# Loading the padded key tile kZ in two half-tile steps, with the score matmuls waiting per half

A Trainium2 kernel in raw Bass, reviewed for correctness before it was run.

## The reference

~~~python
import numpy as np
import jax
import jax.numpy as jnp
def _softmax(x, axis=-1):
    return jax.nn.softmax(x, axis=axis)
def _gelu(x):
    return jax.nn.gelu(x, approximate=True)
def _silu(x):
    return jax.nn.silu(x)
def _sigmoid(x):
    return jax.nn.sigmoid(x)
def _layernorm(x, axis=-1, eps=1e-05):
    m = jnp.mean(x, axis=axis, keepdims=True)
    v = jnp.var(x, axis=axis, keepdims=True)
    return (x - m) / jnp.sqrt(v + eps)
def _scatter_add(tgt, idx, src, axis=0):
    return tgt.at[idx].add(src)
def _segment_sum(src, seg, n):
    return jax.ops.segment_sum(src, seg, n)
kernel_name = 'mk_vit_tower_cls_d1_tok_img1024_r4_d450f7'
def setup_inputs(seed: int=0):
    np.random.seed(seed)
    _w = jnp.asarray
    def _rec_inputs():
        import jax
        import jax.numpy as jnp
        _rk = jax.random.key(seed)
        x = -0.00016672 + 0.999947 * jax.random.normal(jax.random.fold_in(_rk, 1), (128, 3, 224, 224), jnp.float32)
        cls_tok = 0.02 * jax.random.normal(jax.random.fold_in(_rk, 5), (1, 1, 256), jnp.float32)
        return (x, cls_tok)
    x, cls_tok = _rec_inputs()
    def _L0_tok_setup():
        import jax, jax.numpy as jnp
        import numpy as np
        PATCH = 16
        key = jax.random.key(seed)
        k1, k2, k3 = jax.random.split(key, 3)
        B, C, H, Wd = (64, 3, 96, 96)
        patch_dim = C * PATCH * PATCH
        embed_dim = 256
        x = jax.random.normal(k1, (B, C, H, Wd), dtype=jnp.float32)
        W = jax.random.normal(k2, (embed_dim, patch_dim), dtype=jnp.float32) * patch_dim ** (-0.5)
        b = jax.random.normal(k3, (embed_dim,), dtype=jnp.float32) * 0.01
        return {'x': x, 'W': W, 'b': b}
    _L0_tok_all = _L0_tok_setup()
    _L0_tok_in = {k: v for k, v in _L0_tok_all.items() if k in ('W', 'b')}
    del _L0_tok_all
    def _L0_attn_setup():
        import jax, jax.numpy as jnp
        import numpy as np
        B, T, D = (2, 512, 256)
        H = 16
        HD = D // H
        DL = 128
        NR = 64
        EPS = 1.1920929e-07
        def _rms_norm(x, w):
            ms = jnp.mean(jnp.square(x), axis=-1, keepdims=True)
            return x * jax.lax.rsqrt(ms + EPS) * w
        key = jax.random.key(seed)
        ks = jax.random.split(key, 10)
        s = 0.02
        return {'x': jax.random.normal(ks[0], (B, T, D), dtype=jnp.float32), 'W_DQ': jax.random.normal(ks[1], (DL, HD), dtype=jnp.float32) * s, 'W_UQ': jax.random.normal(ks[2], (HD, DL), dtype=jnp.float32) * s, 'W_DKV': jax.random.normal(ks[3], (2 * DL, HD), dtype=jnp.float32) * s, 'W_UKV': jax.random.normal(ks[4], (2 * HD, 2 * DL), dtype=jnp.float32) * s, 'W_QR': jax.random.normal(ks[5], (NR, HD), dtype=jnp.float32) * s, 'W_KR': jax.random.normal(ks[6], (NR, HD), dtype=jnp.float32) * s, 'W_O': jax.random.normal(ks[7], (HD, HD), dtype=jnp.float32) * s, 'q_norm_w': jnp.ones((HD,), dtype=jnp.float32), 'k_norm_w': jnp.ones((HD,), dtype=jnp.float32)}
    _L0_attn_all = _L0_attn_setup()
    _L0_attn_in = {k: v for k, v in _L0_attn_all.items() if k in ('W_DQ', 'W_UQ', 'W_DKV', 'W_UKV', 'W_QR', 'W_KR', 'W_O', 'q_norm_w', 'k_norm_w')}
    del _L0_attn_all
    def _L0_ffn_setup():
        import jax, jax.numpy as jnp
        import numpy as np
        B, S, DIM = (4, 1024, 256)
        BASE_COUPLING = 0.1
        NUM_CYCLES = 3
        def _gelu(x):
            return jax.nn.gelu(x, approximate=False)
        def _coupling_net(h, w1, b1, w2, b2, w3, b3, w4, b4):
            h = _gelu(h @ w1 + b1)
            h = _gelu(h @ w2 + b2)
            h = _gelu(h @ w3 + b3)
            return jax.nn.sigmoid(h @ w4 + b4)
        def _global_net(h, w1, b1, w2, b2, w3, b3):
            h = _gelu(h @ w1 + b1)
            h = _gelu(h @ w2 + b2)
            return jax.nn.sigmoid(h @ w3 + b3)
        def _twist(x):
            o_r, o_i, p_r, p_i = jnp.split(x, 4, axis=-1)
            return jnp.concatenate([p_r, -p_i, -o_r, o_i], axis=-1)
        key = jax.random.key(seed)
        ks = jax.random.split(key, 9)
        d = DIM
        def w(k, fan_in, fan_out):
            return jax.random.normal(k, (fan_in, fan_out), dtype=jnp.float32) / np.sqrt(fan_in).astype(np.float32)
        inp = {'x': jax.random.normal(ks[0], (B, S, d), dtype=jnp.float32)}
        cn_dims = [(d, d), (d, d // 2), (d // 2, d // 4), (d // 4, 1)]
        for i, (a, b) in enumerate(cn_dims):
            inp[f'cn_w{i + 1}'] = w(ks[1 + i], a, b)
            inp[f'cn_b{i + 1}'] = jnp.zeros((b,), dtype=jnp.float32)
        gc_dims = [(d, d // 2), (d // 2, d // 4), (d // 4, 1)]
        for i, (a, b) in enumerate(gc_dims):
            inp[f'gc_w{i + 1}'] = w(ks[5 + i], a, b)
            inp[f'gc_b{i + 1}'] = jnp.zeros((b,), dtype=jnp.float32)
        inp['adaptive_range'] = jnp.full((1,), 0.2, dtype=jnp.float32)
        return inp
    _L0_ffn_all = _L0_ffn_setup()
    _L0_ffn_in = {k: v for k, v in _L0_ffn_all.items() if k in ('cn_w1', 'cn_b1', 'cn_w2', 'cn_b2', 'cn_w3', 'cn_b3', 'cn_w4', 'cn_b4', 'gc_w1', 'gc_b1', 'gc_w2', 'gc_b2', 'gc_w3', 'gc_b3', 'adaptive_range')}
    del _L0_ffn_all
    return {'x': x, 'cls_tok': cls_tok, 'L0_tok_W': _L0_tok_in['W'], 'L0_tok_b': _L0_tok_in['b'], 'L0_attn_W_DQ': _L0_attn_in['W_DQ'], 'L0_attn_W_UQ': _L0_attn_in['W_UQ'], 'L0_attn_W_DKV': _L0_attn_in['W_DKV'], 'L0_attn_W_UKV': _L0_attn_in['W_UKV'], 'L0_attn_W_QR': _L0_attn_in['W_QR'], 'L0_attn_W_KR': _L0_attn_in['W_KR'], 'L0_attn_W_O': _L0_attn_in['W_O'], 'L0_attn_q_norm_w': _L0_attn_in['q_norm_w'], 'L0_attn_k_norm_w': _L0_attn_in['k_norm_w'], 'L0_ffn_cn_w1': _L0_ffn_in['cn_w1'], 'L0_ffn_cn_b1': _L0_ffn_in['cn_b1'], 'L0_ffn_cn_w2': _L0_ffn_in['cn_w2'], 'L0_ffn_cn_b2': _L0_ffn_in['cn_b2'], 'L0_ffn_cn_w3': _L0_ffn_in['cn_w3'], 'L0_ffn_cn_b3': _L0_ffn_in['cn_b3'], 'L0_ffn_cn_w4': _L0_ffn_in['cn_w4'], 'L0_ffn_cn_b4': _L0_ffn_in['cn_b4'], 'L0_ffn_gc_w1': _L0_ffn_in['gc_w1'], 'L0_ffn_gc_b1': _L0_ffn_in['gc_b1'], 'L0_ffn_gc_w2': _L0_ffn_in['gc_w2'], 'L0_ffn_gc_b2': _L0_ffn_in['gc_b2'], 'L0_ffn_gc_w3': _L0_ffn_in['gc_w3'], 'L0_ffn_gc_b3': _L0_ffn_in['gc_b3'], 'L0_ffn_adaptive_range': _L0_ffn_in['adaptive_range']}
def reference(x, cls_tok, L0_tok_W, L0_tok_b, L0_attn_W_DQ, L0_attn_W_UQ, L0_attn_W_DKV, L0_attn_W_UKV, L0_attn_W_QR, L0_attn_W_KR, L0_attn_W_O, L0_attn_q_norm_w, L0_attn_k_norm_w, L0_ffn_cn_w1, L0_ffn_cn_b1, L0_ffn_cn_w2, L0_ffn_cn_b2, L0_ffn_cn_w3, L0_ffn_cn_b3, L0_ffn_cn_w4, L0_ffn_cn_b4, L0_ffn_gc_w1, L0_ffn_gc_b1, L0_ffn_gc_w2, L0_ffn_gc_b2, L0_ffn_gc_w3, L0_ffn_gc_b3, L0_ffn_adaptive_range):
    import jax
    import jax.numpy as jnp
    def _L0_tok_ref(x, W, b):
        import jax, jax.numpy as jnp
        import numpy as np
        PATCH = 16
        B, C, H, Wd = x.shape
        ph = pw = PATCH
        gh, gw = (H // ph, Wd // pw)
        patches = x.reshape(B, C, gh, ph, gw, pw)
        patches = patches.transpose(0, 2, 4, 1, 3, 5).reshape(B, gh * gw, C * ph * pw)
        out = jnp.einsum('bnp,dp->bnd', patches, W) + b
        return out
    def _L0_attn_ref(x, W_DQ, W_UQ, W_DKV, W_UKV, W_QR, W_KR, W_O, q_norm_w, k_norm_w):
        import jax, jax.numpy as jnp
        import numpy as np
        B, T, D = (2, 512, 256)
        H = 16
        HD = D // H
        DL = 128
        NR = 64
        EPS = 1.1920929e-07
        def _rms_norm(x, w):
            ms = jnp.mean(jnp.square(x), axis=-1, keepdims=True)
            return x * jax.lax.rsqrt(ms + EPS) * w
        b, t, d = x.shape
        scale = HD ** (-0.5)
        xh = x.reshape(b, t, H, HD).transpose(0, 2, 1, 3)
        c_q = jnp.einsum('bhtd,ld->bhtl', xh, W_DQ)
        q_c = jnp.einsum('bhtl,dl->bhtd', c_q, W_UQ)
        q_c_norm = _rms_norm(q_c, q_norm_w)
        q_r = jnp.einsum('bhtd,rd->bhtr', q_c_norm, W_QR)
        q = jnp.concatenate([q_c_norm, q_r], axis=-1)
        c_kv = jnp.einsum('bhtd,ld->bhtl', xh, W_DKV)
        kv = jnp.einsum('bhtl,dl->bhtd', c_kv, W_UKV)
        k_c, v_c = (kv[..., :HD], kv[..., HD:])
        k_c_norm = _rms_norm(k_c, k_norm_w)
        k_r = jnp.einsum('bhtd,rd->bhtr', xh, W_KR)
        k = jnp.concatenate([k_c_norm, k_r], axis=-1)
        scores = jnp.einsum('bhqd,bhkd->bhqk', q, k) * scale
        causal = jnp.triu(jnp.full((t, t), -jnp.inf, dtype=scores.dtype), k=1)
        attn = jax.nn.softmax(scores + causal, axis=-1)
        ctx = jnp.einsum('bhqk,bhkd->bhqd', attn, v_c)
        out = jnp.einsum('bhtd,od->bhto', ctx, W_O)
        return out.transpose(0, 2, 1, 3).reshape(b, t, d)
    def _L0_ffn_ref(x, cn_w1, cn_b1, cn_w2, cn_b2, cn_w3, cn_b3, cn_w4, cn_b4, gc_w1, gc_b1, gc_w2, gc_b2, gc_w3, gc_b3, adaptive_range):
        import jax, jax.numpy as jnp
        import numpy as np
        B, S, DIM = (4, 1024, 256)
        BASE_COUPLING = 0.1
        NUM_CYCLES = 3
        def _gelu(x):
            return jax.nn.gelu(x, approximate=False)
        def _coupling_net(h, w1, b1, w2, b2, w3, b3, w4, b4):
            h = _gelu(h @ w1 + b1)
            h = _gelu(h @ w2 + b2)
            h = _gelu(h @ w3 + b3)
            return jax.nn.sigmoid(h @ w4 + b4)
        def _global_net(h, w1, b1, w2, b2, w3, b3):
            h = _gelu(h @ w1 + b1)
            h = _gelu(h @ w2 + b2)
            return jax.nn.sigmoid(h @ w3 + b3)
        def _twist(x):
            o_r, o_i, p_r, p_i = jnp.split(x, 4, axis=-1)
            return jnp.concatenate([p_r, -p_i, -o_r, o_i], axis=-1)
        global_context = x.mean(axis=1, keepdims=True)
        gf = _global_net(global_context, gc_w1, gc_b1, gc_w2, gc_b2, gc_w3, gc_b3)
        out = x
        for _ in range(NUM_CYCLES):
            tf = _coupling_net(out, cn_w1, cn_b1, cn_w2, cn_b2, cn_w3, cn_b3, cn_w4, cn_b4)
            combined = 0.7 * gf + 0.3 * tf
            coupling = BASE_COUPLING + adaptive_range * (combined - 0.5) * 2.0
            out = out + coupling * _twist(out)
        return out
    h = _L0_tok_ref(x, L0_tok_W, L0_tok_b)
    h = jnp.concatenate([jnp.broadcast_to(cls_tok, (h.shape[0], 1, h.shape[2])), h], axis=1)
    h = h + _L0_attn_ref(_layernorm(h, axis=-1), L0_attn_W_DQ, L0_attn_W_UQ, L0_attn_W_DKV, L0_attn_W_UKV, L0_attn_W_QR, L0_attn_W_KR, L0_attn_W_O, L0_attn_q_norm_w, L0_attn_k_norm_w)
    h = h + _L0_ffn_ref(_layernorm(h, axis=-1), L0_ffn_cn_w1, L0_ffn_cn_b1, L0_ffn_cn_w2, L0_ffn_cn_b2, L0_ffn_cn_w3, L0_ffn_cn_b3, L0_ffn_cn_w4, L0_ffn_cn_b4, L0_ffn_gc_w1, L0_ffn_gc_b1, L0_ffn_gc_w2, L0_ffn_gc_b2, L0_ffn_gc_w3, L0_ffn_gc_b3, L0_ffn_adaptive_range)
    return h
_drawn_inputs = setup_inputs
def setup_inputs(seed=0):
    import zlib
    import numpy as np
    out = dict(_drawn_inputs(seed))
    spreads = {'L0_attn_q_norm_w': (1.0, 0.6),
     'L0_attn_k_norm_w': (1.0, 0.6),
     'L0_ffn_cn_b1': (0.0, 2.0),
     'L0_ffn_cn_b2': (0.0, 2.0),
     'L0_ffn_cn_b3': (0.0, 2.0),
     'L0_ffn_gc_b1': (0.0, 0.8),
     'L0_ffn_gc_b2': (0.0, 0.8)}
    factors = {'L0_tok_b': 5.527,
     'L0_attn_W_DQ': 8.0,
     'L0_attn_W_UQ': 8.0,
     'L0_attn_W_DKV': 8.0,
     'L0_attn_W_UKV': 8.0,
     'L0_attn_W_QR': 8.0,
     'L0_attn_W_KR': 8.0,
     'L0_attn_W_O': 8.0,
     'L0_ffn_cn_w1': 7.329,
     'L0_ffn_cn_w2': 7.463,
     'L0_ffn_cn_w3': 5.973,
     'L0_ffn_cn_w4': 7.032,
     'L0_ffn_gc_w1': 8.0,
     'L0_ffn_gc_w2': 8.0,
     'L0_ffn_gc_w3': 5.735}
    for name, (base, spread) in spreads.items():
        noise = np.random.default_rng([zlib.crc32(name.encode()), seed]).standard_normal(out[name].shape)
        drawn = base * np.exp(spread * noise) if base else spread * noise
        out[name] = jnp.asarray(drawn.astype(out[name].dtype))
    for name, factor in factors.items():
        out[name] = (out[name] * factor).astype(out[name].dtype)
    return out
~~~

## The kernel before

This version passed the check below.

Parts that the change does not touch are left out, as marked.

~~~python
from contextlib import ExitStack
import concourse.bass as bass
from concourse import mybir
F32 = mybir.dt.float32
BF16 = mybir.dt.bfloat16
F32R = mybir.dt.float32r
ALU = mybir.AluOpType
ACT = mybir.ActivationFunctionType
AX = mybir.AxisListType
P = 128
D = 256
FT = D // P
H = 16
HD = D // H
SLOT = 32
HG = H // 4
LN_EPS = 1e-5
RMS_EPS = 1.1920929e-07
NEG = -1e30
CYCLES = 3
LN_EXP_SET = 6
Q, K, V, R = range(4)
def build(nc, a, out):
    B, _, KT, NP = a["x"].shape
    T = NP + 1
    TS = [P, T - P]
    T1 = TS[1]
    TE = T + T % 2
    E1 = TE - P
    DL = a["wdq"].shape[0]
    NR = a["wqr"].shape[0]
# ... lines 32 to 34 left out
    h1_dram = nc.dram_tensor("h1_scratch", (B, T, D), F32, kind="Internal").ap()
    ctx = ExitStack()
    with ctx:
        def sb(name, shape, dt=F32):
            return ctx.enter_context(nc.sbuf_tensor(name, shape, dt))
        def sem(name):
            return ctx.enter_context(nc.semaphore(name))
        ps = ctx.enter_context(nc.psum_tensor("ps", [P, 8, 512], F32))
# ... lines 43 to 110 left out
        with ExitStack() as first:
            def sb0(name, shape, dt=F32):
                return first.enter_context(nc.sbuf_tensor(name, shape, dt))
            q2 = sb0("q2", [P, 2, H, 4, HD], F32R)
            k2 = sb0("k2", [P, 2, H, 4, HD], F32R)
            qT = sb0("qT", [P, H // 2, TE], F32R)
            kT = sb0("kT", [P, H // 2, TE], F32R)
            qZ = sb0("qZ", [P, 2, H // 2, TE], F32R)
            kZ = sb0("kZ", [P, 2, H // 2, TE], F32R)
            mxP = sb0("mxP", [P, 2, TE], F32R)
        hl = sb("hl", [P, 2, 2, 2, D])
# ... lines 122 to 126 left out
        X = sb("X", [P, 2, 3, FT, N2])
# ... lines 128 to 139 left out
        SB, SA, TT, TK, W = (1, 2), 0, (3, 4), 5, (6, 7)
        SETS = ((SB[0], SB[1], SA), (TT[0], TT[1], TK))
        KB = (TT[0], TT[1], TK, SB[0])
        QB = (SB[1], SA, TT[0], TT[1])
        HB = (SB[1], SA)
        CB = (TK, SB[0])
# ... lines 146 to 157 left out
        ve_done = sem("ve_done")
        rstd_done = sem("rstd_done")
        hn_ready = sem("hn_ready")
        hnT_done = sem("hnT_transposed")
        hnT_ready = sem("hnT_ready")
        qkv_done = sem("qkv_done")
        qkv_ready = sem("qkv_ready")
        sq_ready = sem("sq_ready")
        ss_ready = sem("ss_ready")
        ls_ready = sem("log_ready")
        rs_ready = sem("rs_ready")
        xh_ready = sem("xh_ready")
        y2_ready = sem("y2_ready")
        y2x_ready = sem("y2x_ready")
        rms_ready = sem("rms_ready")
        qk_normed = sem("qk_normed")
        kw_done = sem("kw_done")
        q_high = sem("q_high_parts")
        k_high = sem("k_high_parts")
        q2_ready = sem("q2_ready")
        k2_ready = sem("k2_ready")
        mxP_ready = sem("mxP_ready")
        k_ready = sem("k_ready")
        qk_transposed = sem("qk_transposed")
        qT_ready = sem("qT_ready")
        kT_ready = sem("kT_ready")
        qZ_loaded = sem("q_padded")
        kZ_loaded = sem("k_padded")
        s_done = sem("scores_done")
        s_max = sem("scores_max")
        mx_transposed = sem("mx_transposed")
        t_done = sem("scoresT_done")
        e_done = sem("exp_done")
        m_done = sem("masked")
        pv_done = sem("pv_done")
        ctx0_ready = sem("ctx0_ready")
        ctx1_ready = sem("ctx1_ready")
        ctx_transposed = sem("ctx_transposed")
        rden_done = sem("rden_done")
        att_ready = sem("att_ready")
        h1_ready = sem("h1_ready")
        pool_waits = sem("pool_waits")
        dve_waits = sem("dve_waits")
        def two(name):
            return [sem(f"{name}_c{c}") for c in range(2)]
        hl_loaded, hk_loaded, out_stored = two("hl_loaded"), two("hk_loaded"), two("out_stored")
        bn2_done, mv2_ready, ve2_done, rstd2_done, hn2_ready = (
            two("bn2"), two("mv2"), two("ve2"), two("rstd2"), two("hn2"))
        x_done, x_ready, gsum_ready = two("x_transposed"), two("x_ready"), two("gsum_ready")
        g_done, g_ready, alpha_ready = two("g_done"), two("g_ready"), two("alpha_ready")
        l_done, l_ready = two("layer_done"), two("layer_ready")
        base_ready, u0_ready, u1_ready = two("base_ready"), two("u0_ready"), two("u1_ready")
        x0_new, x1_new = two("x0_new"), two("x1_new")
        y_done, y_ready = two("y_transposed"), two("y_ready")
        PAIRS = B // 4
        def pairs(eng, body):
            if PAIRS == 1:
                body(0, False, False)
            else:
                body(0, False, True)
                if PAIRS > 2:
                    with eng.Fori(1, PAIRS - 1) as i:
                        body(i, True, True)
                body(PAIRS - 1, True, False)
        def state(cyc):
            return 2 - cyc % 2 if cyc else 0
        block = ctx.enter_context(nc.Block())
        small_w = [
            (w_tok[:], a["w_tok"]),
            (tok_add[:, 0, :], a["tok_b"].partition_broadcast(P)),
            (tok_add[:, 1, :], a["tok_b"].partition_broadcast(P)),
            (wk_row[:], a["wk"].partition_broadcast(P)),
            (wq_row[:], a["wq"].partition_broadcast(P)),
            (wdq[:], a["wdq"]), (wuqT[:], a["wuqT"]), (wdkv[:], a["wdkv"]), (wukvT[:], a["wukvT"]),
            (wqr[:], a["wqr"]), (wkr[:], a["wkr"]), (woT[:], a["woT"]),
            (cn_w1[:], a["cn_w1"].rearrange("(t p) m -> p t m", p=P)),
            (cn_w2[:], a["cn_w2"].rearrange("(t p) m -> p t m", p=P)),
            (cn_w3[:], a["cn_w3"]), (cn_w4[:], a["cn_w4"]),
            (cn_b1[:], a["cn_b1"]),
            (cn_b2[:], a["cn_b2"].rearrange("(p o) -> p o", o=1)),
            (cn_b3[:], a["cn_b3"].rearrange("(p o) -> p o", o=1)),
            (cn_b4[:, 0:1], a["cn_b4"].partition_broadcast(P)),
            (gc_w1[:], a["gc_w1"].rearrange("(t p) m -> p t m", p=P)),
            (gc_w2[:], a["gc_w2"]), (gc_w3[:], a["gc_w3"]),
            (gc_b1[:], a["gc_b1"].rearrange("(p o) -> p o", o=1)),
            (gc_b2[:], a["gc_b2"].rearrange("(p o) -> p o", o=1)),
            (gc_b3[:, 0:1], a["gc_b3"].partition_broadcast(P)),
            (ar[:], a["ar"].partition_broadcast(P)),
        ]
        N_CV = 19
        N_W = 16 * (len(small_w) + 1)
        def images(step):
            step(-1, 3, False, False, True)
            step(0, 0, False, True, True)
            step(1, 1, True, True, True)
            step(2, 2, True, True, True)
        def more_images(eng, step):
            with eng.Fori(0, (B - 4) // 4) as i:
                for r in range(4):
                    step(i * 4 + 3 + r, (3 + r) % 4, True, True, True)
            step(B - 1, 3, True, True, False)
            step(B, 0, True, False, False)
            step(B + 1, 1, False, False, False)
        def later(m, n):
            return not isinstance(m, int) or m >= n
        @block.sync
        def _(sp):
            for dst, src in small_w:
                sp.dma_start(dst, src).then_inc(s_w, 16)
            sp.wait_ge(s_w, N_W - 16)
            sp.dma_start(tok_add[0:1, 0, :], a["cls"]).then_inc(s_w, 16)
            def load_x(m, par):
                sp.dma_start(xb[:, par, :, 1:T], a["x"][m]).then_inc(x_loaded[par], 16)
            def store_h1(m, par):
                sp.wait_ge(h1_ready, m * 2 + 1)
                sp.dma_start(h1_dram[m, 0:P, :], h1[:, par, 0, :]).then_inc(h1_stored[par], 16)
                sp.wait_ge(h1_ready, m * 2 + 2)
                sp.dma_start(h1_dram[m, P:T, :], h1[0:T1, par, 1, :]).then_inc(h1_stored[par], 16)
            load_x(0, 0)
            load_x(1, 1)
            sp.wait_ge(s_cv, 1)
            sp.wait_ge(s_pwc, 5)
            for n in range(8):
                sp.dma_start(w_qkv[HD * n:HD * n + HD, :, n, :], small[:, :, :]).then_inc(s_blk, 16)
            sp.wait_ge(s_cv, N_CV)
            def pad(dst, src, s):
                for c in range(2):
                    rows = slice(c * P // 2, c * P // 2 + P // 2)
                    sp.dma_start(dst[rows, c, :, :].bitcast(F32), src[rows, :, :].bitcast(F32)).then_inc(s, 16)
            def step(n, r, old, new, nxt):
                par = r % 2
                if later(n, 2):
                    store_h1(n - 2, par)
                if new:
                    sp.wait_ge(kT_ready, n * 4 + 4)
                    pad(kZ, kT, kZ_loaded)
                    sp.wait_ge(qT_ready, n * 4 + 4)
                    pad(qZ, qT, qZ_loaded)
                if nxt and not (isinstance(n, int) and n + 3 >= B):
                    sp.wait_ge(tok_done, n * 2 + 4)
                    load_x(n + 3, 1 - par)
            images(step)
            with sp.Fori(0, (B - 8) // 4) as i:
                for r in range(4):
                    step(i * 4 + 3 + r, (3 + r) % 4, True, True, True)
            for n in range(B - 5, B + 2):
                step(n, n % 4, n <= B, n < B, n < B - 1)
            for par in range(2):
                sp.wait_ge(h1_stored[par], 16 * B + 1)
            def load2(dst, i, c, s):
                for t in range(2):
                    src = h1_dram[:, t * P:t * P + TS[t], :].rearrange("(g n) p d -> g p n d", n=2)
                    sp.dma_start(dst[0:TS[t], c, t, :, :], src[i * 2 + c]).then_inc(s[c], 16)
            for c in range(2):
                load2(hl, 0, c, hl_loaded)
                load2(hk, 0, c, hk_loaded)
            def store_out(i, c):
                for t in range(2):
                    sp.wait_ge(y_ready[c], i * 2 + t + 1)
                    dst = out[:, t * P:t * P + TS[t], :].rearrange("(g n) p d -> g p n d", n=2)
                    sp.dma_start(dst[i * 2 + c], hk[0:TS[t], c, t, :, :]).then_inc(out_stored[c], 16)
            def next_hl(i):
                for c in range(2):
                    sp.wait_ge(hn2_ready[c], i * 4)
                    load2(hl, i, c, hl_loaded)
            def store_and_next_hk(i):
                for c in range(2):
                    store_out(i, c)
                    sp.wait_ge(out_stored[c], i * 32 + 32)
                    load2(hk, i + 1, c, hk_loaded)
            if PAIRS > 1:
                next_hl(1)
                if PAIRS > 2:
                    with sp.Fori(0, PAIRS - 2) as i:
                        next_hl(i + 2)
                        store_and_next_hk(i)
                store_and_next_hk(PAIRS - 2)
            for c in range(2):
                store_out(PAIRS - 1, c)
            for c in range(2):
                sp.wait_ge(out_stored[c], 32 * PAIRS)
        @block.gpsimd
        def _(pool):
            g = nc.gpsimd
            g.memset(ident[:], 0.0).then_inc(s_cp, 1)
            g.memset(mask0[:], 0.0).then_inc(s_cp, 1)
            g.memset(mask1[:], 0.0).then_inc(s_cp, 1)
            g.memset(sign[:], 1.0).then_inc(s_cp, 1)
            g.memset(power[:], -0.5).then_inc(s_cp, 1)
            g.memset(rms_eps[:], RMS_EPS).then_inc(s_cp, 1)
            for par in range(2):
                g.memset(ve[:, par, :], 0.0).then_inc(h1_stored[par], 1)
            pool.wait_ge(s_cp, 6)
            g.affine_select(out=ident[:], in_=ident[:], compare_op=ALU.not_equal, fill=1.0, base=0,
                            pattern=[[-1, P]], channel_multiplier=1).then_inc(s_cp, 1)
            g.affine_select(out=mask0[:], in_=mask0[:], compare_op=ALU.is_ge, fill=NEG, base=0,
                            pattern=[[0, 4], [-1, P]], channel_multiplier=1).then_inc(s_cp, 1)
            g.affine_select(out=mask1[:], in_=mask1[:], compare_op=ALU.is_ge, fill=NEG, base=0,
                            pattern=[[0, 2], [-1, E1]], channel_multiplier=1).then_inc(s_cp, 1)
            g.affine_select(out=sign[:], in_=sign[:], compare_op=ALU.is_ge, fill=-1.0, base=P // 2 - 1,
                            pattern=[[0, 1]], channel_multiplier=-1).then_inc(s_cp, 1)
            def wait(semaphore, value):
                pool.wait_ge(semaphore, value).then_inc(pool_waits, 1)
            def norm(m, t):
                M = TS[t]
                n = m * 2 + t + 1
                wait(mv_ready, n)
                g.tensor_scalar(ve[:M, t, :], mv[:M, t, 1:2], LN_EPS, None, ALU.add).then_inc(ve_done, 1)
                pool.wait_ge(ve_done, n)
                g.tensor_tensor(rstd[:M, t, :], ve[:M, t, :], power[:M, 0:1], ALU.pow).then_inc(rstd_done, 1)
            def select(m, i):
                wait(e_done, m * 12 + 3 * i + 2)
                v = p0[:, i, :, 0:P]
                g.affine_select(out=v, in_=v, compare_op=ALU.is_ge, fill=0.0, base=0,
                                pattern=[[0, HG], [1, P]], channel_multiplier=-1).then_inc(m_done, 1)
                wait(e_done, m * 12 + 3 * i + 3)
                v = p1[:T1, i, :, :]
                g.affine_select(out=v, in_=v, compare_op=ALU.is_ge, fill=0.0, base=0,
                                pattern=[[0, HG], [1, T1]], channel_multiplier=-1).then_inc(m_done, 1)
            def residual(m, r):
                for t in range(2):
                    M = TS[t]
                    pool.wait_ge(att_ready, m * 2 + t + 1)
                    if later(m, 2):
                        pool.wait_ge(h1_stored[r % 2], m * 16 - 16 * (r % 2) + 1)
                    g.tensor_tensor(h1[:M, r % 2, t, :], h[:M, r, t, :], att[:M, t, :], ALU.add)\
                     .then_inc(h1_ready, 1)
            def step(n, r, old, new, nxt):
                if later(n, 2):
                    residual(n - 2, (r + 2) % 4)
                if old:
                    select(n - 1, 0)
                    select(n - 1, 1)
                if nxt:
                    norm(n + 1, 0)
                if old:
                    select(n - 1, 2)
                    select(n - 1, 3)
                if nxt:
                    norm(n + 1, 1)
            pool.wait_ge(s_w, N_W)
            images(step)
            more_images(pool, step)
            def norm2(i, c):
                wait(mv2_ready[c], i * 4 + 4)
                g.tensor_scalar(ve2[:, c, :], mv2[:, c, :, 1], LN_EPS, None, ALU.add).then_inc(ve2_done[c], 1)
                pool.wait_ge(ve2_done[c], i + 1)
                g.tensor_tensor(rstd2[:, c, :], ve2[:, c, :], power[:, 0:4], ALU.pow).then_inc(rstd2_done[c], 1)
            with pool.Fori(0, PAIRS) as i:
                for c in range(2):
                    norm2(i, c)
        @block.scalar
        def _(act):
            s = nc.scalar
            def copy(o, i_):
                return s.activation(o, i_, ACT.Copy)
            def exps(m, i):
                b0, b1, b2 = SETS[1 - i % 2]
                for jj in range(2):
                    act.wait_ge(t_done, m * 12 + 3 * i + jj + 1)
                    s.activation(p0[:, i, 2 * jj:2 * jj + 2, :],
                                 ps[:, (b0, b1)[jj], 0:2 * TE].rearrange("p (a b) -> p a b", b=TE)[:, :, 0:T],
                                 ACT.Exp).then_inc(e_done, 1)
# ... lines 421 to 428 left out
            def qkv_copy(m, par, t, f):
                M = TS[t]
# ... lines 431 to 434 left out
            def rms(m, t):
                M = TS[t]
# ... lines 437 to 442 left out
            def q_high_part(m, par, t):
                M = TS[t]
# ... lines 445 to 447 left out
            def kT_copy(m, b):
                act.wait_ge(qk_transposed, m * 8 + b + 1)
                copy(kT[:, 2 * b:2 * b + 2, :], ps[:, KB[b], 0:2 * TE].rearrange("p (a b) -> p a b", b=TE))\
                    .then_inc(kT_ready, 1)
            def qT_copy(m, b):
                act.wait_ge(qk_transposed, m * 8 + 4 + b + 1)
                copy(qT[:, 2 * b:2 * b + 2, :], ps[:, QB[b], 0:2 * TE].rearrange("p (a b) -> p a b", b=TE))\
                    .then_inc(qT_ready, 1)
            def step(n, r, old, new, nxt):
# ... lines 457 to 562 left out
        def _(dve):
# ... lines 564 to 567 left out
            v.memset(mxP[:].bitcast(F32), 0.0).then_inc(s_cv, 1)
            v.memset(qZ[:].bitcast(F32), 0.0).then_inc(s_cv, 1)
            v.memset(kZ[:].bitcast(F32), 0.0).then_inc(s_cv, 1)
            v.memset(q2[:].bitcast(F32), 0.0).then_inc(s_cv, 1)
            v.memset(k2[:].bitcast(F32), 0.0).then_inc(s_cv, 1)
# ... lines 573 to 598 left out
            def embed(m, par, t):
                M = TS[t]
# ... lines 601 to 605 left out
            def stats(m, par, t):
                M = TS[t]
# ... lines 608 to 612 left out
            def hn_apply(m, par, t):
                M = TS[t]
# ... lines 615 to 622 left out
            def rms_sum(m, t):
                M = TS[t]
# ... lines 625 to 627 left out
            def rms_mul(m, par, t):
                M = TS[t]
# ... lines 630 to 646 left out
            def k_sum(m, par, t):
                M = TS[t]
# ... lines 649 to 661 left out
            def q_low_part(m, par, t):
                M = TS[t]
# ... lines 664 to 670 left out
            def attend(m):
                for t in range(2):
                    M = TS[t]
# ... lines 674 to 729 left out
            def stats2(i, c):
# ... lines 731 to 735 left out
                for k in range(4):
                    M = TS[k // 2]
                    v.bn_aggr(mv2[:M, c, k, :], st2[:M, c, k, :]).then_inc(mv2_ready[c], 1)
            def apply2(i, c, first):
# ... lines 740 to 742 left out
                for k in range(4):
                    t, n = divmod(k, 2)
                    M = TS[t]
# ... lines 746 to 755 left out
            def update(i, c, cyc, first):
# ... lines 757 to 759 left out
                for f, op in ((0, ALU.add), (1, ALU.subtract)):
                    for im in range(2):
                        cols = slice(im * T, im * T + T)
                        v.scalar_tensor_tensor(base[:, c, f, cols], old[:, 1 - f, cols],
                                               alpha[:, c, im:im + 1], old[:, f, cols], ALU.mult, op)\
# ... lines 765 to 778 left out
            def finish(i, c):
                dve.wait_ge(hk_loaded[c], i * 32 + 32)
                for t in range(2):
                    M = TS[t]
# ... lines 783 to 822 left out
        def _(pe):
# ... lines 824 to 829 left out
            for c in range(2):
                mm = t_.matmul(ps[:HD, 2, 0:HD], wukvT[:, c, HD:2 * HD], wdkv[:, c, :], start=c == 0, stop=c == 1)
            mm.then_inc(s_pw, 1)
            t_.matmul(ps[:HD, 3, 0:HD], wkr[:], wqr[:], start=True, stop=True).then_inc(s_pw, 1)
            pe.wait_ge(s_pwc, 3)
            t_.matmul(ps[:HD, 4, 0:HD], a_v[:], woT[:], start=True, stop=True).then_inc(s_pw, 1)
            pe.wait_ge(s_cv, N_CV)
            pe.wait_ge(s_pwc, 5)
            pe.wait_ge(s_cp, 10)
            def tok(m, par, t, ks):
                M = TS[t]
                for k in ks:
                    mm = t_.matmul(ps[:M, W[t], 0:D], xb[:, par, k, t * P:t * P + M], w_tok[:, k, :],
                                   start=k == 0, stop=k == KT - 1)
                if KT - 1 in ks:
                    mm.then_inc(tok_done, 1)
            def mx_transpose(m):
                for t in range(2):
                    M = TS[t]
                    mm = t_.transpose(ps[:H, SA, t * P:t * P + M], mx[:M, t, :], ident[:M, :M])
                mm.then_inc(mx_transposed, 1)
            def hn_transpose(m, t):
                M = TS[t]
                pe.wait_ge(hn_ready, m * 2 + t + 1)
                for f in range(FT):
                    mm = t_.transpose(ps[:, HB[t], f * T + t * P:f * T + t * P + M],
                                      hn[:M, t, f * P:f * P + P], ident[:M, :M])
                mm.then_inc(hnT_done, 1)
            def project(m, t, f):
                M = TS[t]
                t_.matmul(ps[:M, W[f], :], hnT[:, f, t * P:t * P + M],
                          w_qkv[:].rearrange("p s h d -> p (s h d)"), start=True, stop=True).then_inc(qkv_done, 1)
            def scoresT(m, i):
                n = m * 12 + 3 * i
                b0, b1, b2 = SETS[1 - i % 2]
                def products(b, x_, j, keys, queries):
                    M, N = keys.stop - keys.start, queries.stop - queries.start
                    t_.matmul(ps[:M, b, x_ * 2 * N:x_ * 2 * N + 2 * N].rearrange("p (a b) -> p a b", b=N),
                              kT[:, j, keys], qZ[:, :, j, queries], start=x_ == 0, stop=False)
                def less_max(b, x_, j, keys, queries, last):
                    M, N = keys.stop - keys.start, queries.stop - queries.start
                    mm = t_.matmul(ps[:M, b, x_ * 2 * N:x_ * 2 * N + 2 * N].rearrange("p (a b) -> p a b", b=N),
                                   pair_sel[:, j:j + 1].to_broadcast([P, M]), mxP[:, :, queries],
                                   start=False, stop=last)
                    if last:
                        mm.then_inc(t_done, 1)
                first = [(b, 0, 2 * i + x_, slice(0, P), slice(0, TE)) for x_, b in enumerate((b0, b1))]
                second = [(b2, x_, 2 * i + x_, slice(P, T), slice(P, TE)) for x_ in range(2)]
                if i == 0:
                    pe.wait_ge(qZ_loaded, m * 32 + 32)
                for x_ in range(2):
                    if i > 1:
                        pe.wait_ge(e_done, n - 5 + x_)
                    products(*first[x_])
                if i == 0:
                    pe.wait_ge(mxP_ready, m * 2 + 2)
                for x_ in range(2):
                    less_max(*first[x_], True)
                if i > 1:
                    pe.wait_ge(e_done, n - 3)
                for x_ in range(2):
                    products(*second[x_])
                for x_ in range(2):
                    less_max(*second[x_], x_ == 1)
            def pv(m, par, jj):
                pe.wait_ge(m_done, m * 8 + 4 * jj + 4)
                for j2 in range(2):
                    j = 2 * jj + j2
                    for i in range(4):
                        t_.matmul(ps[SLOT * i:SLOT * i + HD + 1, W[jj], j2 * T:j2 * T + T],
                                  qkv[:, par, 0, V, 4 * j + i, 0:HD + 1], p0[:, j, i, :], start=True, stop=False,
                                  tile_position=(0, SLOT * i))
                    for i in range(4):
                        mm = t_.matmul(ps[SLOT * i:SLOT * i + HD + 1, W[jj], j2 * T + P:j2 * T + T],
                                       qkv[:T1, par, 1, V, 4 * j + i, 0:HD + 1], p1[:T1, j, i, :], start=False, stop=True,
                                       tile_position=(0, SLOT * i))
                mm.then_inc(pv_done, 1)
            def qk_transpose(x2, banks, b):
                for j2 in range(2):
                    h = 2 * (2 * b + j2)
                    for t in range(2):
                        M = (P, E1)[t]
                        mm = t_.transpose(ps[:, banks[b], j2 * TE + t * P:j2 * TE + t * P + M].bitcast(F32R),
                                          x2[:M, t, h:h + 2, :, :].rearrange("p h s d -> p (h s d)"),
                                          ident_r[:M, :M])
                mm.then_inc(qk_transposed, 1)
            def ctx_transpose(m, t):
                M = TS[t]
                for j in range(4):
                    mm = t_.transpose(ps[:M, CB[t], j * P:j * P + P], ctxT[:, j, t * P:t * P + M], ident[:, :])
                mm.then_inc(ctx_transposed, 1)
            def scores(m, i):
                n = m * 12 + 3 * i
                b0, b1, b2 = SETS[i % 2]
                if i > 1:
                    pe.wait_ge(s_max, n - 5)
                for x_ in range(2):
                    j = 2 * i + x_
                    t_.matmul(ps[:, b2, x_ * 2 * P:x_ * 2 * P + 2 * P].rearrange("p (a b) -> p a b", b=P),
                              qT[:, j, 0:P], kZ[:, :, j, 0:P], start=x_ == 0, stop=False)
                t_.matmul(ps[:, b2, :], ident_b[:], mask0[:].rearrange("p a b -> p (a b)"), start=False, stop=True)\
                  .then_inc(s_done, 1)
                for jj, b in enumerate((b0, b1)):
                    if i > 1:
                        pe.wait_ge(s_max, n - 4 + jj)
                    bank = ps[:T1, b, 0:2 * TE].rearrange("p (a b) -> p a b", b=TE)
                    j = 2 * i + jj
                    t_.matmul(bank, qT[:, j, P:T], kZ[:, :, j, :], start=True, stop=False)
                    t_.matmul(bank[:, :, P:TE], ident_b[:T1, :T1], mask1[:T1], start=False, stop=True)\
                      .then_inc(s_done, 1)
            def step(n, r, old, new, nxt):
                o, x, par, xpar = n - 1, n + 1, r % 2, 1 - r % 2
                def embed_part(t, part):
                    tok(x, xpar, t, (2 * part, 2 * part + 1))
                if new:
                    if isinstance(n, int) and n == 0:
                        pe.wait_ge(s_blk, 128)
                    pe.wait_ge(hnT_ready, n * 2 + 1)
                    project(n, 0, 0)
                    project(n, 0, 1)
                    pe.wait_ge(hnT_ready, n * 2 + 2)
                if old:
                    if later(n, 2):
                        pe.wait_ge(att_ready, n * 2 - 2)
                    pe.wait_ge(qT_ready, n * 4)
                    pe.wait_ge(kZ_loaded, n * 32)
                    scores(o, 0)
                    scores(o, 1)
                if new:
                    pe.wait_ge(qkv_ready, n * 4 + 1)
                    project(n, 1, 0)
                if old:
                    scores(o, 2)
                if new:
                    pe.wait_ge(qkv_ready, n * 4 + 2)
                    project(n, 1, 1)
                if old:
                    scores(o, 3)
                if nxt:
                    pe.wait_ge(x_loaded[xpar], x * 8 + 16 - 8 * xpar)
                    if new:
                        pe.wait_ge(qkv_ready, n * 4 + 3)
                    embed_part(0, 0)
                if old:
                    pe.wait_ge(s_max, n * 12)
                    mx_transpose(o)
                if nxt:
                    embed_part(0, 1)
                if old:
                    scoresT(o, 0)
                if nxt:
                    embed_part(0, 2)
                if old:
                    scoresT(o, 1)
                if nxt:
                    if new:
                        pe.wait_ge(qkv_ready, n * 4 + 4)
                    embed_part(1, 0)
                if old:
                    scoresT(o, 2)
                if nxt:
                    embed_part(1, 1)
                if old:
                    scoresT(o, 3)
                if nxt:
                    embed_part(1, 2)
                if new:
                    pe.wait_ge(k2_ready, n * 2 + 2)
                    if old:
                        pe.wait_ge(e_done, n * 12 - 3)
                    qk_transpose(k2, KB, 0)
                    qk_transpose(k2, KB, 1)
                    qk_transpose(k2, KB, 2)
                    if old:
                        pe.wait_ge(e_done, n * 12)
                    qk_transpose(k2, KB, 3)
                if old:
                    if nxt:
                        pe.wait_ge(h_ready, x * 2 + 1)
                    elif new:
                        pe.wait_ge(qkv_ready, n * 4 + 4)
                    pv(o, xpar, 0)
                if new:
                    pe.wait_ge(q2_ready, n * 2 + 2)
                    qk_transpose(q2, QB, 0)
                    qk_transpose(q2, QB, 1)
                if old:
                    if nxt:
                        pe.wait_ge(h_ready, x * 2 + 2)
                    pv(o, xpar, 1)
                if new:
                    pe.wait_ge(kT_ready, n * 4 + 2)
                    qk_transpose(q2, QB, 2)
                    qk_transpose(q2, QB, 3)
                if nxt:
                    if new:
                        pe.wait_ge(qT_ready, n * 4 + 2)
                    hn_transpose(x, 0)
                    hn_transpose(x, 1)
                if old:
                    if new:
                        pe.wait_ge(kT_ready, n * 4 + 4)
                    pe.wait_ge(ctx0_ready, n)
                    pe.wait_ge(ctx1_ready, n)
                    ctx_transpose(o, 0)
                    ctx_transpose(o, 1)
            images(step)
            more_images(pe, step)
            def x_transpose(i, c):
                pe.wait_ge(hn2_ready[c], i * 4 + 4)
                for f in range(FT):
                    for k in range(4):
                        t, n = divmod(k, 2)
                        M = TS[t]
                        mm = t_.transpose(ps[:, 4 * c + f, n * T + t * P:n * T + t * P + M],
                                          hn2[:M, c, k, f * P:f * P + P], ident[:M, :M])
                    mm.then_inc(x_done[c], 1)
            def gnet(i, c, l):
                b = 4 * c + 3
                if l == 0:
                    pe.wait_ge(gsum_ready[c], i + 1)
                    for f in range(FT):
                        mm = t_.matmul(ps[:G1, b, 0:2], gc_w1[:, f, :], gsum[:, c, f, :], start=f == 0,
                                       stop=f == FT - 1)
                else:
                    pe.wait_ge(g_ready[c], i * 3 + l)
                    mm = t_.matmul(ps[:G2, b, 0:2], gc_w2[:], ga1[:, c, :], start=True, stop=True) if l == 1 else \
                        t_.matmul(ps[:, b, 0:2], gc_w3r[:], ga2[:, c, :], start=True, stop=True)
                mm.then_inc(g_done[c], 1)
            def layer(i, c, cyc, l, prev=True, nxt=True):
                n = (i * CYCLES + cyc) * 5
                last = cyc == CYCLES - 1
                if l == 0:
                    if last and nxt:
                        pe.wait_ge(x_ready[c], i * 2 + 4)
                    for f in range(FT):
                        if cyc:
                            pe.wait_ge((x0_new, x1_new)[f][c], i * CYCLES + cyc)
                        elif f == 0:
                            pe.wait_ge(x_ready[c], i * 2 + 2)
                        for mt in range(2):
                            mm = t_.matmul(ps[:, 4 * c + mt, 0:N2], cn_w1[:, f, mt * P:mt * P + P],
                                           X[:, c, state(cyc), f, :], start=f == 0, stop=f == FT - 1)
                            if f == FT - 1:
                                mm.then_inc(l_done[c], 1)
                elif l == 1:
                    if cyc == 0 and prev:
                        pe.wait_ge(y_ready[c], i * 2)
                    for f in range(2):
                        pe.wait_ge(l_ready[c], n + f + 1)
                        mm = t_.matmul(ps[:, 4 * c + 2, 0:N2], cn_w2[:, f, :], a1[:, c, f, :], start=f == 0, stop=f == 1)
                    mm.then_inc(l_done[c], 1)
                elif l == 2:
                    pe.wait_ge(l_ready[c], n + 3)
                    pe.wait_ge(g_ready[c], i * 3 + 6 if last and nxt and c else i * 3 + 4 if last and nxt else i * 3 + 3)
                    t_.matmul(ps[:F3, 4 * c + 3, 0:N2], cn_w3[:], a2[:, c, :], start=True, stop=True)\
                      .then_inc(l_done[c], 1)
                else:
# ... lines 1088 to 1090 left out
            def y_transpose(i, c, nxt):
# ... lines 1092 to 1095 left out
                for t in range(2):
                    M = TS[t]
# ... lines 1098 to 1143 left out
def kernel(**inputs):
# ... lines 1145 to 1151 left out
    S = 16
    gh, gw = Hh // S, Ww // S
    KT = C * S * S // P
# ... lines 1155 to 1173 left out
    for n, arr in arrays.items():
        arr = np.ascontiguousarray(arr)
        feeds[f"in_{n}"] = arr
        aps[n] = nc.dram_tensor(f"in_{n}", arr.shape, mybir.dt.from_np(arr.dtype), kind="ExternalInput").ap()
    shape = (B, gh * gw + 1, D)
    out = nc.dram_tensor("out", shape, F32, kind="ExternalOutput").ap()
# ... lines 1180 to 1183 left out
~~~

## The change

The padded key tile `kZ` is filled from `kT` by DMA, and until now the DMAs waited for all four key copies of an image. The change splits the fill into head pairs 0–3 and 4–7, so the first half goes out once two of the four `kT` copies are done. The tensor engine then waits for the first half before `scores(o, 0)` and `scores(o, 1)`, and for the whole tile only before `scores(o, 2)`. This takes part of the DMA's fixed cost off the path into the scores.

~~~diff
--- before.py
+++ after.py
@@ -279,21 +279,22 @@
             sp.wait_ge(s_pwc, 5)
             for n in range(8):
                 sp.dma_start(w_qkv[HD * n:HD * n + HD, :, n, :], small[:, :, :]).then_inc(s_blk, 16)
             sp.wait_ge(s_cv, N_CV)
-            def pad(dst, src, s):
+            def pad(dst, src, pairs_, s):
                 for c in range(2):
                     rows = slice(c * P // 2, c * P // 2 + P // 2)
-                    sp.dma_start(dst[rows, c, :, :].bitcast(F32), src[rows, :, :].bitcast(F32)).then_inc(s, 16)
+                    sp.dma_start(dst[rows, c, pairs_, :].bitcast(F32), src[rows, pairs_, :].bitcast(F32)).then_inc(s, 16)
             def step(n, r, old, new, nxt):
                 par = r % 2
                 if later(n, 2):
                     store_h1(n - 2, par)
                 if new:
-                    sp.wait_ge(kT_ready, n * 4 + 4)
-                    pad(kZ, kT, kZ_loaded)
+                    for half in range(2):
+                        sp.wait_ge(kT_ready, n * 4 + 2 * half + 2)
+                        pad(kZ, kT, slice(4 * half, 4 * half + 4), kZ_loaded)
                     sp.wait_ge(qT_ready, n * 4 + 4)
-                    pad(qZ, qT, qZ_loaded)
+                    pad(qZ, qT, slice(0, H // 2), qZ_loaded)
                 if nxt and not (isinstance(n, int) and n + 3 >= B):
                     sp.wait_ge(tok_done, n * 2 + 4)
                     load_x(n + 3, 1 - par)
             images(step)
@@ -951,15 +952,16 @@
                 if old:
                     if later(n, 2):
                         pe.wait_ge(att_ready, n * 2 - 2)
                     pe.wait_ge(qT_ready, n * 4)
-                    pe.wait_ge(kZ_loaded, n * 32)
+                    pe.wait_ge(kZ_loaded, n * 64 - 32)
                     scores(o, 0)
                     scores(o, 1)
                 if new:
                     pe.wait_ge(qkv_ready, n * 4 + 1)
                     project(n, 1, 0)
                 if old:
+                    pe.wait_ge(kZ_loaded, n * 64)
                     scores(o, 2)
                 if new:
                     pe.wait_ge(qkv_ready, n * 4 + 2)
                     project(n, 1, 1)
~~~

## The check

The check is the build for the chip, then a run in the instruction-level simulator with its race detector on. The run must end, and the outputs must be finite and agree with the reference within bounds. The ways it can end:

A. it passes
B. a data race: two accesses to the same memory (SBUF, PSUM or DRAM) that nothing orders, a PSUM bank conflict among them
C. a semaphore race: a wait that different increments can meet, or an increment or clear that is not ordered with a wait and can change what the wait sees
D. deadlock or hang: instructions wait on each other for ever, whether the build finds the cycle, the simulator stops, or the run times out
E. NaN or inf turns up in an output or on the way
F. wrong values: finite, but they differ from the reference by more than the check allows
G. a read of memory that was never written or still holds another tile's data, or an access out of bounds
H. the build refuses the kernel: no space, an operand or instruction that the hardware rules do not allow, or a check of the builder such as low-precision accumulation
I. the chip stops the program with an error

## The review, before the run

**Slices against readers.** `kT_copy(m, b)` writes pairs `2*b:2*b + 2`, so copies 0 and 1 give pairs 0–3. The first-half DMAs move `slice(0, 4)` after `kT_ready >= 4n+2`, and the second half moves `slice(4, 8)` after `4n+4`. `scores(o, i)` reads `j = 2*i + x_`, so i = 0, 1 use pairs 0–3 and i = 2, 3 use pairs 4–7. This assumes ACT copies b in rising order, which the existing wait `kT_ready, n * 4 + 2` before reuse of banks KB[0] and KB[1] already relies on. Safe.

**Totals.** Each image now issues four kZ DMAs of 16, which is 64. At PE step n the image is o = n−1, so the full count is `n * 64` and the nominal first-half count is 64(n−1)+32 = `n * 64 - 32`. At step B the wait is 64·B, and images 0 to B−1 supply exactly that. No shortfall, no new wait cycle; SP's two waits follow ACT's order.

**Overwriting kZ while it is read.** The first half for image n is issued after `kT_ready >= 4n+2`. That needs `qk_transpose(k2, KB, 1)` of image n, which PE issues after all four `scores(o, …)` of the same step. Safe, although the load now starts earlier.

**Overwriting kT while a DMA reads it.** The next `kT_copy` follows a PE transpose, and PE has by then passed `kZ_loaded, n * 64` before `scores(o, 2)`. Safe.

**qZ.** `slice(0, H // 2)` is the old full range: two DMAs, 32 per image, and `qZ_loaded, m * 32 + 32` still matches.

**Shapes and dtypes.** Both sides are 64 partitions × 4 × TE as F32 bitcasts, inside the tensors. The zero halves of kZ still come from the memset ordered by `s_cv, N_CV`. Numerics are unchanged.

**The intermediate wait on kZ_loaded: least trust.** Take n = 1 at PE, waiting for `kZ_loaded >= 32`. Image 0 has four DMAs on this one semaphore: A0 and A1 (pairs 0–3, c = 0 and 1), then B0 and B1 (pairs 4–7).

SP issues B0 and B1 as soon as `kT_ready >= 4`. It does not wait for A0 or A1 to land, nor for PE to pass its wait for 32. PE reaches that wait only in step 1, while B0 and B1 belong to SP's step 0. Nothing orders B's increments after that wait.

So 32 can be reached by A0 + A1, by A0 + B0, by B0 + B1, or by a mix of single-engine increments. The shared issuing queue does not help. The Trainium skill's DMA page says completion is not FIFO per issuing engine, and that two in-flight DMAs sharing a semaphore can meet a wait before the earlier one has landed. If B0 counts in place of A1, `scores(o, 0)` reads rows 64–127 of kZ while A1 is still writing them.

The same holds at every step, with `n * 64 - 32`. The later `n * 64` wait is sound: it needs all four DMAs, and the next image's DMAs cannot be issued until PE has moved past it.

The earlier code has no precedent for a partial count in the parts shown. `kZ_loaded, n * 32`, `qZ_loaded`, `s_blk, 128` and `h1_stored` each wait for everything issued so far. `x_loaded` is split by parity, and `hl_loaded`, `hk_loaded` and `out_stored` by chain. A separate semaphore per half would close the hole: 32 per image each, waited on at `n * 32`.

A detector that compares increments with waits should report this as a semaphore race. If it reported only memory accesses, the same hole would appear as a data race on kZ. If it trusted in-order DMA completion, the run would pass, because the nominal counts are right.

Chances: A 12%, B 8%, C 76%, D 1%, E 0.5%, F 1%, G 0.5%, H 0.5%, I 0.5%.

Forecast: C.

## The result

The version failed with a semaphore race.

~~~text
SemaphoreRace: PE (I-3758) waits for semaphore $141 k_padded >= 32, which can be met by SP (I-97) (incremented it to 16), SP (I-98) (incremented it to 32) and also by SP (I-100) (incremented it to 48), SP (I-101) (incremented it to 64): on hardware the wait may pass after either.
~~~

## The repair

A later version passed the same check. Against the failing version:

~~~diff
--- before.py
+++ after.py
@@ -176,19 +176,19 @@
         k_high = sem("k_high_parts")
         q2_ready = sem("q2_ready")
         k2_ready = sem("k2_ready")
         mxP_ready = sem("mxP_ready")
         k_ready = sem("k_ready")
         qk_transposed = sem("qk_transposed")
         qT_ready = sem("qT_ready")
         kT_ready = sem("kT_ready")
         qZ_loaded = sem("q_padded")
-        kZ_loaded = sem("k_padded")
+        kZ_loaded = [sem("k_padded_pairs0_3"), sem("k_padded_pairs4_7")]
         s_done = sem("scores_done")
         s_max = sem("scores_max")
         mx_transposed = sem("mx_transposed")
         t_done = sem("scoresT_done")
         e_done = sem("exp_done")
         m_done = sem("masked")
         pv_done = sem("pv_done")
         ctx0_ready = sem("ctx0_ready")
         ctx1_ready = sem("ctx1_ready")
@@ -285,19 +285,19 @@
                     rows = slice(c * P // 2, c * P // 2 + P // 2)
                     sp.dma_start(dst[rows, c, pairs_, :].bitcast(F32), src[rows, pairs_, :].bitcast(F32)).then_inc(s, 16)
             def step(n, r, old, new, nxt):
                 par = r % 2
                 if later(n, 2):
                     store_h1(n - 2, par)
                 if new:
                     for half in range(2):
                         sp.wait_ge(kT_ready, n * 4 + 2 * half + 2)
-                        pad(kZ, kT, slice(4 * half, 4 * half + 4), kZ_loaded)
+                        pad(kZ, kT, slice(4 * half, 4 * half + 4), kZ_loaded[half])
                     sp.wait_ge(qT_ready, n * 4 + 4)
                     pad(qZ, qT, slice(0, H // 2), qZ_loaded)
                 if nxt and not (isinstance(n, int) and n + 3 >= B):
                     sp.wait_ge(tok_done, n * 2 + 4)
                     load_x(n + 3, 1 - par)
             images(step)
             with sp.Fori(0, (B - 8) // 4) as i:
                 for r in range(4):
                     step(i * 4 + 3 + r, (3 + r) % 4, True, True, True)
@@ -947,26 +947,26 @@
                         pe.wait_ge(s_blk, 128)
                     pe.wait_ge(hnT_ready, n * 2 + 1)
                     project(n, 0, 0)
                     project(n, 0, 1)
                     pe.wait_ge(hnT_ready, n * 2 + 2)
                 if old:
                     if later(n, 2):
                         pe.wait_ge(att_ready, n * 2 - 2)
                     pe.wait_ge(qT_ready, n * 4)
-                    pe.wait_ge(kZ_loaded, n * 64 - 32)
+                    pe.wait_ge(kZ_loaded[0], n * 32)
                     scores(o, 0)
                     scores(o, 1)
                 if new:
                     pe.wait_ge(qkv_ready, n * 4 + 1)
                     project(n, 1, 0)
                 if old:
-                    pe.wait_ge(kZ_loaded, n * 64)
+                    pe.wait_ge(kZ_loaded[1], n * 32)
                     scores(o, 2)
                 if new:
                     pe.wait_ge(qkv_ready, n * 4 + 2)
                     project(n, 1, 1)
                 if old:
                     scores(o, 3)
                 if nxt:
                     pe.wait_ge(x_loaded[xpar], x * 8 + 16 - 8 * xpar)
                     if new:
~~~

## Why

The fault lies in two lines that do not fit together. SP fills kZ in two halves, and both halves increment one semaphore: `pad(kZ, kT, slice(4 * half, 4 * half + 4), kZ_loaded)`. PE then tries to recognise the first half by a partial count: `pe.wait_ge(kZ_loaded, n * 64 - 32)`.

The numbers in the message can be counted out. Each call of `pad` issues two DMAs of 16, one for each c, so an image adds 64 in four DMAs. The counts 16, 32, 48 and 64 are therefore image 0's four DMAs. I-97 and I-98 are pairs 0–3, and I-100 and I-101 are pairs 4–7.

The wait for 32 occurs only at n = 1, where `n * 64 - 32` is 32. It guards `scores(o, 0)` and `scores(o, 1)` of image 0.

Between the two halves SP waits only for `kT_ready`, which ACT raises. It does not wait for the first pair of DMAs to land, and it does not wait for PE to pass its wait for 32. Image 0 is filled in SP's step 0, while PE reaches its wait in step 1. All four DMAs can then be in flight at once.

Each moves 64 rows over the same 16 engines, and each engine posts its own increment of 1. Engines that run ahead can post increments for pairs 4–7 while others have not finished pairs 0–3, and such a mix can bring the count to 32. By the Trainium skill's DMA page an engine's increment lands only after that engine's earlier writes, so the mix, not a whole later DMA overtaking an earlier one, is the way that page supports here. The message counts by whole DMAs: the wait "can be met by" I-97 and I-98 "and also by" I-100 and I-101. The labels "incremented it to 16" and "incremented it to 32" follow issue order, and the count alone does not say whose increments made it up.

The second wait, `pe.wait_ge(kZ_loaded, n * 64)`, is sound. It needs all four DMAs. The next image's DMAs need `kT_ready` values that depend on PE's `qk_transpose(k2, KB, …)`, and those come later in the same step. The old single wait `n * 32` was sound for the same reason.

The repair makes `kZ_loaded` a list of two semaphores. `kZ_loaded[half]` in the call of `pad` sends each half to its own semaphore. Each one rises by 32 per image, from exactly the two DMAs of that half.

PE's `pe.wait_ge(kZ_loaded[0], n * 32)` now asks for everything issued so far on that semaphore, and the other half cannot supply any of it. The next image cannot supply it either: its first half waits for `kT_ready, n * 4 + 2`, which needs PE transposes behind this wait.

The second wait, now `pe.wait_ge(kZ_loaded[1], n * 32)`, had no fault to remove. It had to change because the semaphore was split. No line of the repair is unrelated.

This cures the fault, since the order that was missing now exists: `scores(o, 0)` starts only when pairs 0–3 have landed in both halves of the partitions. The repaired version passed the same check.

The evidence does not settle whether an actual wrong read of kZ took place in the simulated run, whether the same wait on later trips would have been reported too, or whether the split saves any time.

## On a chip

Yes, by the skill's DMA page, which reports stale data on trn2 when two DMAs in flight share one semaphore and a wait is met by the later one's early engine completions. Here `scores(o, 0)` could multiply by kZ rows that still hold the previous image, or the memset zeros for image 0, and give finite wrong scores without an error. How often the timing would allow it on a chip is not shown.

## The review in hindsight

The review was right in both the letter and the place. The deciding step was to write out image 0's four DMAs, A0, A1, B0 and B1, against the wait for 32, and to ask what holds B back. It found that SP "does not wait for A0 or A1 to land, nor for PE to pass its wait for 32". The tool message names the same four increments and the same value.

It also separated the partial wait from the sound `n * 64` wait. The remedy it named, one semaphore per half with `n * 32` on each, is the repair that passed. Its checks of slices, totals and reuse of kT agree with the printed code. The repair keeps the slices and changes the counts only because the semaphore is split. Of the ways to 32 that it listed, the mix of single-engine increments is the one that the DMA page supports for these four DMAs.

## What to carry to other kernels

When a transfer is split so that a consumer can start on the first part, check whether the parts still share a semaphore. Where the parts are DMAs that can be in flight at once, give each part that is waited for separately its own semaphore, and make each wait ask for everything issued on it so far. Then check that the next trip's increments cannot start before either the wait has passed or all the increments that it counts have landed.
